# A change to a kernel

A Trainium2 kernel in raw Bass. Each change is traced through the code before it is run; then its result is given, and at the end why.

## The inputs

From the reference program:

~~~python
kernel_name = 'mk_flamingo_gated_d2_seqx_r8_6de8d7'
~~~

The reference program's inputs, by name, type and shape:

~~~text
x: float32 [16, 128, 256]
ctx_2048: float32 [16, 128, 256]
mask_Bx1x2048_fk1: float32 [16, 1, 256]
g_xattn: float32 [2]
g_ffn: float32 [2]
L0_xattn_time_decay: float32 [256]
L0_xattn_time_first: float32 [256]
L0_ffn_gate_w: float32 [704, 256]
L0_ffn_up_w: float32 [704, 256]
L0_ffn_down_w: float32 [256, 704]
L0_ffn_gate_s: float32 [704]
L0_ffn_up_s: float32 [704]
L0_ffn_down_s: float32 [256]
L1_xattn_Wq: float32 [128, 128]
L1_xattn_bq: float32 [128]
L1_xattn_Wk: float32 [128, 128]
L1_xattn_bk: float32 [128]
L1_xattn_Wv: float32 [128, 128]
L1_xattn_bv: float32 [128]
L1_ffn_Wg: float32 [256, 8]
L1_ffn_W1: float32 [8, 256, 352]
L1_ffn_W3: float32 [8, 256, 352]
L1_ffn_W2: float32 [8, 352, 256]
L1_ffn_sw1: float32 [256, 352]
L1_ffn_sw3: float32 [256, 352]
L1_ffn_sw2: float32 [352, 256]
~~~

## The kernel

This version passes the check below. Parts that the changes do not touch are left out, as marked.

~~~python
from contextlib import ExitStack
import concourse.bass as bass
from concourse import mybir
fp32 = mybir.dt.float32
bf16 = mybir.dt.bfloat16
u32 = mybir.dt.uint32
ALU = mybir.AluOpType
ACT = mybir.ActivationFunctionType
AX = mybir.AxisListType
P = 128
B, C = 16, 256
NG, GB = 4, 4
# ... lines 13 to 15 left out
HEADS, HD = 16, 8
T = 256
# ... lines 18 to 24 left out
STACK = 60
def width(i, n):
    return min(P, n - i * P)
class Chain:
    def __init__(self, eng, sem, start=0):
        self.eng, self.sem, self.start, self.n = eng, sem, start, 0
    def do(self, ins):
        ins.then_inc(self.sem, 1)
        self.n += 1
        return self.n
    def wait(self, n=None):
        self.eng.wait_ge(self.sem, self.start + (self.n if n is None else n))
def flamingo_kernel(nc, x, ctx, mask, g_xattn, g_ffn, time_decay, time_first, gate_wT, up_wT, down_wT,
                    gate_s, up_s, down_s, wqT, bq, wkT, bk, wvT, bv, Wg, W1, W3, W2, sw1, sw3, sw2, out):
    stack_scr = nc.dram_tensor("stack_scr", [B, 2, STACK * HEADS, T], bf16).ap()
    mask_scr = nc.dram_tensor("mask_scr", [9, B, T], bf16).ap()
# ... lines 41 to 46 left out
    with ExitStack() as keep:
# ... lines 48 to 51 left out
        psum = keep.enter_context(nc.psum_tensor("psum", [P, 8 * 512], fp32))
        bank = [psum[:, i * 512:(i + 1) * 512] for i in range(8)]
# ... lines 54 to 70 left out
        maskT = sb("maskT", [P, 2, B])
# ... lines 72 to 93 left out
        def alone(eng):
            eng.sem_inc(s_alone[{nc.sync: "sp", nc.vector: "dve", nc.tensor: "pe", nc.gpsimd: "pool"}[eng]], 1)
        def layer_norm_stats(ch, src, n, stats=stats, mv=mv, veps=veps):
# ... lines 97 to 104 left out
        def layer_norm_steps(ch, src, dst, n, s_var, s_rstd, nth):
            layer_norm_stats(ch, src, n).then_inc(s_var, 1)
            ch.eng.wait_ge(s_rstd, nth)
# ... lines 108 to 114 left out
        def power_step(eng, n, s_var, s_rstd, nth):
            eng.wait_ge(s_var, nth)
            eng.tensor_tensor(rstd[:, 0:n], veps[:, 0:n], neghalf[:, 0:n], ALU.pow).then_inc(s_rstd, 1)
# ... lines 118 to 144 left out
        def dve_turn4(dve, g, h, to):
            dve.wait_ge(m_z4T, 2 * g + h + 1)
            dve.tensor_copy(ZT4[:, h, GT * g:GT * (g + 1)], to).then_inc(m_zt, 1)
        with ExitStack() as part:
            wkv = part.enter_context(ExitStack())
            def sbp(name, shape, dt=fp32):
                return sb(name, shape, dt, part)
# ... lines 152 to 247 left out
            DB = [bank[6], bank[7]]
# ... lines 249 to 329 left out
            def dve_recip(dve, g, h):
                dve.wait_ge(s_den, 2 * g + h + 1)
                dve.reciprocal(DEN[:, h, :], DEN[:, h, :]).then_inc(s_rec, 1)
# ... lines 333 to 400 left out
            HALF_I = INTER - (NI - 1) * P
            HALF_T = GT // 2
            def pe_gu(pe, g, i, sides=(0, 1)):
                for side in sides:
# ... lines 405 to 408 left out
                    to, w = bank[2 * (i % 2) + side], (gw, uw)[side]
# ... lines 410 to 437 left out
            def pe_down(pe, g, j, DB, between=None):
# ... lines 439 to 442 left out
                to = [DB[f][:, j * C:(j + 1) * C] for f in range(2)]
# ... lines 444 to 451 left out
                for f in range(2):
                    rows = slice(HALF_I * f, HALF_I * (f + 1))
# ... lines 454 to 464 left out
            with nc.Block() as block:
                @block.sync
                def _(sp):
                    for primed_sem in at_one:
                        sp.sem_inc(primed_sem, 1)
                    def load_x(g, landed=s_x):
                        sp.dma_start(X[:, bass.ds(GB * g, GB), :], xt[:, bass.ds(GB * g, GB), :]).then_inc(landed, 16)
# ... lines 472 to 476 left out
                    for dst, src in ((wk[:], wkT), (wv[:], wvT)):
                        sp.dma_start(dst, src).then_inc(s_wkv, 16)
                    load_ctx(1)
                    sp.dma_start(mrow[:], mask).then_inc(s_mask, 16)
                    sp.dma_start(mfine[:], mask.rearrange("b (c t) -> (b c) t", t=B * T // P)).then_inc(s_mask, 16)
# ... lines 482 to 490 left out
                    small = [(gs[:, 0:NI - 1], gate_s[0:(NI - 1) * P].rearrange("(i p) -> p i", p=P)),
                             (us[:, 0:NI - 1], up_s[0:(NI - 1) * P].rearrange("(i p) -> p i", p=P)),
                             *[(dst[HALF_I * f:HALF_I * (f + 1), NI - 1:NI], src[(NI - 1) * P:INTER].rearrange("(p a) -> p a", a=1))
                               for dst, src in ((gs, gate_s), (us, up_s)) for f in range(2)],
# ... lines 495 to 497 left out
                    with nc.allow_non_contiguous_dma(reason="small vectors"):
                        for dst, src in small:
                            sp.dma_start(dst, src).then_inc(s_ld, 16)
# ... lines 501 to 503 left out
                    for dst, src in ((wgt[:, :, 0:NE], Wg.rearrange("(h p) e -> p h e", p=P)),
# ... lines 505 to 508 left out
                        sp.dma_start(dst, src).then_inc(s_late, 16)
                    sp.wait_ge(s_mp, 1)
                    sp.dma_start(mask_scr.rearrange("s b (c t) -> (b c) s t", t=B * T // P),
                                 mparts[:, :, :, :].rearrange("p a r t -> p (a r) t")).then_inc(s_mps, 16)
                    sp.wait_ge(s_mps, 16)
                    def mask_rows(side, lo, hi):
                        return stack_scr[:, side, (48 + lo) * HEADS:(48 + hi) * HEADS, :]
                    def same(row, n):
                        return row.unsqueeze(1).broadcast_to([B, n * HEADS, T])
                    def each(part, r):
                        return same(mask_scr[3 * part + r], 1)
                    nil = zeros[0:B, 0:T // 2].bitcast(bf16)
                    rows = [(mask_rows(0, 0, 3), same(mask_scr[0], 3)), (mask_rows(0, 3, 5), same(mask_scr[1], 2)),
# ... lines 522 to 527 left out
                    assert len(rows) == N_ROWS
                    for dst, src in rows:
                        sp.dma_start(dst, src).then_inc(s_mst, 16)
                    sp.wait_ge(s_mst, 16 * N_ROWS)
                @block.scalar
                def _(act):
# ... lines 534 to 537 left out
                    with nc.allow_non_contiguous_dma(reason="small vectors"):
                        for dst, src in chain:
                            act.dma_start(dst, src).then_inc(s_chain, 16)
# ... lines 541 to 566 left out
                    with act.Fori(0, NG - 2) as g:
# ... lines 568 to 571 left out
                def _(pool):
# ... lines 573 to 594 left out
                    pool.tensor_tensor(dw[:, :, :], dw[:, :, :], dsb[:, :].unsqueeze(1).broadcast_to([P, NI, C]),
# ... lines 596 to 599 left out
                    power_step(pool, GB, s_var2, s_rstd2, 1)
                    def pool_group(g, last):
# ... lines 602 to 607 left out
                        power_step(pool, GB, s_var2, s_rstd2, g + 2)
                        if not last:
                            pool_sums(pool, g + 2, 0)
                    with pool.Fori(0, NG - 2) as g:
# ... lines 612 to 647 left out
                def _(dve):
                    ch = Chain(dve, s_dvech)
# ... lines 650 to 661 left out
                    dve.tensor_copy(maskT[:, :, :].rearrange("p h b -> p (h b)"), bank[0][:, 0:2 * B]).then_inc(s_mT2, 1)
# ... lines 663 to 674 left out
                    ch.do(dve.tensor_scalar(wq[:], wq[:], HD ** -0.5, None, ALU.mult))
                    ch.do(dve.tensor_scalar(bqk[:, 0:1], bqk[:, 0:1], HD ** -0.5, None, ALU.mult))
# ... lines 677 to 709 left out
                    with dve.Fori(0, NG - 2) as g:
                        dve_group(Chain(dve, s_dvech, before + CH1 * g), g, False)
                    before += CH1 * (NG - 2)
                    dve_group(Chain(dve, s_dvech, before), NG - 2, True)
# ... lines 714 to 716 left out
            with ExitStack() as att:
                def sbp(name, shape, dt=fp32):
                    return sb(name, shape, dt, att)
                def semp(name):
                    return sem(name, att)
                NS = GB
                HALF = HEADS // 2
                QKA = sbp("QKA", [P, NS, 2, HALF, T], bf16)
                VP = sbp("VP", [P, NS, 2, HEADS, 32])
                MB = sbp("MB", [P, NS, T])
                Z3 = sbp("Z3", [P, T])
                QK = sbp("QK", [P, 2 * T])
                PARTS = sbp("PARTS", [P, 6, T], bf16)
                VF = sbp("VF", [P, 2, P])
                MX = sbp("MX", [P, 2, HEADS, 2])
# ... lines 732 to 738 stand in the diff
                a_qa = [semp(f"a_qa{k}") for k in range(NS)]
                a_mx = [semp(f"a_mx{k}") for k in range(NS)]
                a_dve = semp("a_dve")
                a_pool = semp("a_pool")
                a_var = semp("a_var")
                a_rstd = semp("a_rstd")
                a_z3 = semp("a_z3")
                a_proj = semp("a_proj")
                a_qk = semp("a_qk")
                a_masked = semp("a_masked")
                a_part = semp("a_part")
                a_rest = semp("a_rest")
# ... lines 751 to 754 left out
                a_red = semp("a_red")
                a_mxT = semp("a_mxT")
                a_nm = semp("a_nm")
# ... lines 758 to 763 left out
                a_ya = semp("a_ya")
                a_yo = semp("a_yo")
                a_x3 = semp("a_x3")
                a_mg = semp("a_mg")
                SBK = [bank[0], bank[1]]
                THIRDS = [n % 3 for n in range(HEADS - 1)] + [1]
                SBK3, TBK3 = bank[0:3], bank[3:6]
                def last_use(n):
# ... lines 772 to 778 stand in the diff
                    return g + (k + ahead) // GB, (k + ahead) % GB
                def pe_proj_q(pe, g, k):
                    pe.wait_ge(a_z3, GB * g + k + 1)
                    pe.matmul(MISC[:, 0:T], wq[:], Z3[:], start=True, stop=True).then_inc(a_proj, 1)
                def rows_of(h):
                    lo = 64 * (h // HALF)
                    return slice(lo, lo + STACK), h % HALF
                def head_of(n):
                    return n // 2 + HALF * (n % 2)
                def score(pe, k, n, tt, to):
# ... lines 789 to 798 stand in the diff
                def score_filled(pe, g, k, n):
                    if n == 0:
                        pe.wait_ge(a_qa[k], 32 * (g + 1))
                def score_bank(pe, g, k, n):
                    score_filled(pe, g, k, n)
                    pe.wait_ge(a_red, HEADS * (GB * g + k) + last_use(n) + 1)
                def turned_bank(pe, g, k, i, st, half):
                    b, m = GB * g + k, turned_at(i, st, half)
                    if m == 0:
                        pe.wait_ge(a_mx[k], 32 * (g + 1))
                    if later(HEADS * b + last_use(m) + 1):
                        pe.wait_ge(a_exp, HEADS * b + last_use(m) + 1)
                def pe_scores(pe, g, k, p, SBK):
                    for n in (2 * p, 2 * p + 1):
                        score_filled(pe, g, k, n)
                        if later(HEADS * (GB * g + k) + n - 1):
                            pe.wait_ge(a_red, HEADS * (GB * g + k) + n - 1)
                    for tt in range(2):
                        for n in (2 * p, 2 * p + 1):
                            last = score(pe, k, n, tt, SBK[n % 2])
                            if tt == 1:
                                last.then_inc(a_s, 1)
                def pe_scoresT(pe, g, k, i, st):
                    turned_bank(pe, g, k, i, st, 1)
                    turned_bank(pe, g, k, i, st, 0)
                    score_T(pe, k, i, st, 2)
                    score_T(pe, k, i, st, 0)
                    score_T(pe, k, i, st, 3).then_inc(a_st, 1)
                    score_T(pe, k, i, st, 1).then_inc(a_st, 1)
                def pe_both(pe, to_score, to_turn, p):
                    i, st = p // 2, p % 2
                    for n, half in ((2 * p, 1), (2 * p + 1, 0)):
                        to = SBK3[THIRDS[n]]
                        score_bank(pe, *to_score, n)
                        score(pe, to_score[1], n, 0, to)
                        turned_bank(pe, *to_turn, i, st, half)
                        score_T(pe, to_turn[1], i, st, 2 * half)
                        score(pe, to_score[1], n, 1, to).then_inc(a_s, 1)
                        score_T(pe, to_turn[1], i, st, 2 * half + 1).then_inc(a_st, 1)
                def pe_mxT(pe, g, k):
                    pe.wait_ge(a_red, HEADS * (GB * g + k + 1))
                    pe.transpose(MISC[0:2 * HEADS, 0:P], MX[:, k % 2, :, :].rearrange("p h t -> p (h t)"),
                                 ident[:]).then_inc(a_mxT, 1)
                def pe_pv(pe, g, k, i, st):
                    b = GB * g + k
                    if i == 0 and st == 0:
# ... lines 845 to 856 stand in the diff
                    for tt in range(2):
                        for grp in range(2):
                            last = pe.transpose(MISC[:, (2 * tt + grp) * P:(2 * tt + grp + 1) * P],
                                                AV[:, grp, tt * P:(tt + 1) * P], ident[:])
                    last.then_inc(a_yT, 1)
                def pe_yo(pe, b):
                    pe.wait_ge(a_ya, b + 1)
                    for tt in range(2):
                        last = pe.transpose(MISC[:, tt * P:(tt + 1) * P], YA[:, tt, :], ident[:])
                    last.then_inc(a_yo, 1)
                def dve_stats(dve, ch, b, step):
                    if step == 0:
# ... lines 869 to 874 stand in the diff
                        ch.wait()
                        dve.tensor_scalar(veps[:, 0:1], mv[:, 0:1, 1], EPS, None, ALU.add).then_inc(a_var, 1)
                LN_COUNT = lambda b: 1 if isinstance(b, int) and b < GB else b - 2
                def dve_z3(dve, b):
                    n = b if isinstance(b, int) and b < GB else 0
                    dve.wait_ge(a_rstd, LN_COUNT(b))
                    if later(b):
                        dve.wait_ge(a_proj, b)
                    dve.tensor_scalar(Z3[:], xb(b), mv[:, n, 0:1], rstd[:, n:n + 1], ALU.subtract, ALU.mult).then_inc(a_z3, 1)
                def dve_reduce(dve, g, k, n, SBK=None):
                    b, par = GB * g + k, k % 2
                    if n == 0 and later(b - 1):
                        dve.wait_ge(a_mxT, b - 1)
                    dve.wait_ge(a_s, HEADS * b + n + 1)
# ... lines 889 to 919 stand in the diff
                def part_of(r):
                    return PARTS[:, r:6 - r:5 - 2 * r, :]
                QK2 = QK[:, :].rearrange("p (c t) -> p c t", c=2)
                def act_qk(act, b):
                    act.wait_ge(a_proj, b + 1)
                    if later(b):
                        act.wait_ge(a_rest, 2 * b)
                    act.activation(QK[:, 0:T], MISC[:, 0:T], ACT.Identity, bias=bqk[:, 0:1]).then_inc(a_qk, 1)
# ... lines 928 to 935 left out
                def act_nm(act, b):
# ... lines 937 to 939 left out
                    act.activation(NM[:], MISC[0:2 * HEADS, 0:P], ACT.Copy, scale=-1.0).then_inc(a_nm, 1)
                def act_exp(act, g, k, i, st):
                    b = GB * g + k
                    n = 8 * b + 2 * i + st
                    for half in (1, 0):
                        m = turned_at(i, st, half)
                        act.wait_ge(a_st, HEADS * b + m + 1)
                        if half == 1 and later(n - 3):
                            act.wait_ge(a_pv, n - 3)
                        act.activation(PT[:, i % 2, st, 2 * half:2 * half + 2, :].rearrange("p j t -> p (j t)"),
                                       TBK3[THIRDS[m]], ACT.Exp).then_inc(a_exp, 1)
# ... lines 951 to 953 left out
                def pool_masked(pool, g, k):
                    b = GB * g + k
                    pool.wait_ge(a_cx[k], 16 * (g + 1))
                    if later(b):
                        pool.wait_ge(a_rest, 2 * b)
                    pool.tensor_tensor(QK[:, T:2 * T], KR[:, bass.ds(b, 1), :].rearrange("p b t -> p (b t)"), MB[:, k, :], ALU.mult)
                    pool.wait_ge(a_qk, b + 1)
                    pool.tensor_tensor(QK[:, 0:T], QK[:, 0:T], MB[:, k, :], ALU.mult).then_inc(a_masked, 1)
                def pool_rest(pool, b, r):
                    pool.wait_ge(a_part, 2 * b + r + 1)
                    pool.tensor_tensor(QK2 if r == 0 else part_of(2), QK2, part_of(r), ALU.subtract).then_inc(a_rest, 1)
                def pool_vp(pool, pch, g, k):
                    b = GB * g + k
                    pch.do(pool.tensor_tensor(VF[:, :, :], VR[:, bass.ds(b, 1), :, :].rearrange("p b s c -> p (b s) c"),
                                              bvb[:, :].unsqueeze(1).broadcast_to([P, 2, P]), ALU.add))
# ... lines 969 to 981 stand in the diff
                    if later(b):
                        pool.wait_ge(a_mscr, 16 * b)
                    nil = zeros[0:2 * HEADS, 0:P]
                    for r in range(2):
                        if r > 0:
                            pch.wait()
                        pch.do(pool.tensor_tensor(NP[:, r, :], NM[:], nil, ALU.add))
                        pch.wait()
                        last = pool.tensor_tensor(NM[:] if r == 0 else NP[:, 2, :], NM[:], NP[:, r, :], ALU.subtract)
                        if r == 0:
                            pch.do(last)
# ... lines 993 to 995 left out
                def sp_mask(sp, g, k):
                    sp.dma_start(MB[:, k, :], mask[bass.ds(GB * g + k, 1), :].broadcast_to([P, T])).then_inc(a_cx[k], 16)
                def sp_store(sp, g, k):
                    b = GB * g + k
                    sp.wait_ge(a_rest, 2 * b + 2)
                    alone(sp)
                    to = stack_scr[bass.ds(b, 1), :, 0:6 * P, :].rearrange("o q (r c) t -> (o c) q r t", c=P)
                    for side, block, parts in ((0, 0, (0, 3)), (1, 0, (3, 6)), (0, 3, (0, 2)), (1, 3, (4, 6)),
                                               (0, 5, (0, 1)), (1, 5, (5, 6))):
                        lo, hi = parts
                        dst, src = to[:, side, block:block + hi - lo, :], PARTS[:, lo:hi, :]
                        sp.dma_start(dst, src).then_inc(a_scr, 16)
                def sp_fill(sp, g, k):
                    b = GB * g + k
                    sp.wait_ge(a_scr, 16 * N_STORE * (b + 1))
                    alone(sp)
                    if later(b - 3):
                        sp.wait_ge(a_s, HEADS * (b - 1) + 1)
                        alone(sp)
                    scr = stack_scr[bass.ds(b, 1), :, :, :].rearrange("o q (r f h) t -> f (o r) q (h t)", f=2, h=HALF)
                    for half in range(2):
                        sp.dma_start(QKA[64 * half:64 * half + STACK, k, :, :, :].rearrange("p q h t -> p q (h t)"),
                                     scr[half]).then_inc(a_qa[k], 16)
                def sp_max_store(sp, g, k):
                    b = GB * g + k
                    sp.wait_ge(a_np, b + 1)
                    alone(sp)
                    sp.dma_start(max_scr[k % 2].rearrange("r p c -> p r c"), NP[:, :, :]).then_inc(a_mscr, 16)
                def sp_max_fill(sp, g, k):
                    sp.wait_ge(a_mscr, 16 * (GB * g + k + 1))
                    alone(sp)
                    for half in range(2):
                        lo = 64 * half + STACK - 3
                        sp.dma_start(QKA[lo:lo + 3, k, 0, :, :],
                                     max_scr[k % 2, :, HEADS * half:HEADS * (half + 1), :].rearrange("r (h t) c -> r h (t c)", t=2))\
# ... lines 1031 to 1053 stand in the diff
                DB = [bank[2], bank[3]]
                G3 = NG - 1
                LN4, TURN4 = 3, 9
                with nc.Block() as block:
                    @block.sync
                    def _(sp):
                        for k in range(GB):
                            sp_mask(sp, 0, k)
                        for b in range(AHEAD_V):
                            sp_store(sp, 0, b)
                            sp_fill(sp, 0, b)
                            if b == 0:
                                sp.wait_ge(a_masked, 1)
                                alone(sp)
# ... lines 1068 to 1070 left out
                        sp_store(sp, 0, AHEAD_V)
                        def sp_batch(g, k):
                            b = GB * g + k
                            if there(b, 3):
                                sp_fill(sp, *at(g, k, 3))
                            if there(b, 1):
                                sp_max_store(sp, *at(g, k, 1))
                            if there(b, 5):
                                sp.wait_ge(a_masked, b + 2)
                                alone(sp)
                                sp_mask(sp, *at(g, k, 5))
                            if there(b, 1):
                                sp_max_fill(sp, *at(g, k, 1))
                            if there(b, 4):
                                sp_store(sp, *at(g, k, 4))
                        for b in range(3):
                            sp_batch(0, b)
                        with sp.Fori(0, NG - 2) as g:
                            for k in range(3, 3 + GB):
                                sp_batch(*at(g, 0, k))
                        for b in range(GB * (NG - 2) + 3, B):
                            sp_batch(*divmod(b, GB))
                    @block.scalar
                    def _(act):
                        act_qk(act, 0)
                        act_part(act, 0, 0)
                        for i in range(NI):
# ... lines 1098 to 1100 left out
                            elif i > 1:
                                act_part(act, i // 2, i % 2)
                            if i in (1, 3):
                                act_qk(act, i // 2 + 1)
                        act_nm(act, 0)
                        act_qk(act, AHEAD_V)
                        act_part(act, AHEAD_V, 0)
                        act_part(act, AHEAD_V, 1)
                        act.wait_ge(s_dn, 1 + 2 * NG)
                        def slot(_, g, k, p):
                            b = GB * g + k
                            if p == 1 and there(b, -1):
                                act_av(act, b - 1)
                            if there(b):
# ... lines 1115 to 1122 stand in the diff
                    @block.gpsimd
                    def _(pool):
                        pch = Chain(pool, a_pool)
                        power_step(pool, GB, a_var, a_rstd, 1)
                        for b in range(AHEAD_V):
                            pool_masked(pool, 0, b)
                            pool_rest(pool, b, 0)
                            pool_rest(pool, b, 1)
# ... lines 1131 to 1140 stand in the diff
                        pool_masked(pool, 0, AHEAD_V)
                        pool_rest(pool, AHEAD_V, 0)
                        pool_rest(pool, AHEAD_V, 1)
                        def slot(pch, g, k, p):
# ... lines 1145 to 1156 stand in the diff
                                pool_vp(pool, pch, *at(g, k, AHEAD_V))
                        turns(pool, slot, pch, a_pool, NP_STEPS + VF_STEPS)
                    @block.tensor
                    def _(pe):
                        def project(b):
                            if b > 0:
                                pe.wait_ge(a_qk, b)
                            pe_proj_q(pe, 0, b)
                        pairs = [(b, p) for b in range(2) for p in range(8)]
                        def pair():
                            b, p = pairs.pop(0)
                            pe_scores(pe, 0, b, p, PRO)
                            if (b, p) == (1, 0):
                                pe.wait_ge(a_qk, AHEAD_V)
                                pe_mxT(pe, 0, 0)
                            if (b, p) == (1, 3):
                                pe.wait_ge(a_nm, 1)
                                pe_proj_q(pe, 0, AHEAD_V)
# ... lines 1175 to 1190 left out
                        pe.wait_ge(a_red, 2 * HEADS)
                        def slot(_, g, k, p):
                            b = GB * g + k
                            i, st = p // 2, p % 2
                            if p == 1 and there(b, -1):
                                pe_pv(pe, *at(g, k, -1), 3, st)
                            if there(b, AHEAD_S):
                                pe_both(pe, at(g, k, AHEAD_S), (g, k), p)
                            elif there(b):
                                pe_scoresT(pe, g, k, i, st)
                            if i > 0 and there(b):
                                pe_pv(pe, g, k, i - 1, st)
# ... lines 1203 to 1220 stand in the diff
                                pe_yT(pe, b - 1)
                            if p == 5 and there(b, -1):
                                pe_yo(pe, b - 1)
                            if tail(b, p) in range(TURN4, TURN4 + 2 * G3):
                                pe_turn4(pe, *divmod(tail(b, p) - TURN4, 2), SBK[(tail(b, p) - TURN4) % 2])
                        turns(pe, slot, None, None, 0)
                    @block.vector
                    def _(dve):
                        fch = Chain(dve, s_dvech, after_wkv[0])
                        ln4 = Chain(dve, m_ln)
                        ch = Chain(dve, a_dve)
                        last_of = layer_norm_stats(ch, xt_tile(0), GB)
                        last_of.then_inc(a_var, 1)
                        dve.tensor_scalar(maskG[:, :, :], maskT[:, :, :], tg[:, 1:2], None, ALU.mult).then_inc(a_mg, 1)
                        dve_z3(dve, 0)
                        def reduces(b, lo, hi):
                            for h in range(lo, hi):
                                dve_reduce(dve, 0, b, h, PRO)
                        dve_z3(dve, 1)
                        for i in range(NI):
# ... lines 1241 to 1244 left out
                            if i in (2, 4):
                                dve_z3(dve, i // 2 + 1)
                        reduces(0, 4, 16)
                        reduces(1, 0, 12)
                        dve_x2(dve, G3, DB)
                        reduces(1, 12, 16)
# ... lines 1251 to 1270 stand in the diff
                                dve_y(dve, ch, b - 1)
                            if p == 5 and there(b, -1):
                                dve_x3(dve, b - 1)
                            if tail(b, p) in range(LN4, LN4 + G3):
                                dve_statistics(ln4, tail(b, p) - LN4)
                            if tail(b, p) in range(LN4 + 1, LN4 + 1 + G3):
# ... lines 1277 to 1283 stand in the diff
            def semp(name):
                return sem(name, part)
            at_one = []
            def primed(name):
                at_one.append(semp(name))
                return at_one[-1]
# ... lines 1290 to 1360 left out
            with nc.Block() as block:
                @block.sync
                def _(sp):
                    for primed_sem in at_one:
                        sp.sem_inc(primed_sem, 1)
                    def load_w13(e, s):
                        for dst, src in ((WE1[:, s, :, :], W1), (WE3[:, s, :, :], W3)):
                            sp.dma_start(dst, src[bass.ds(e, 1), :, :].rearrange("e (h p) i -> p (e h) i", p=P))\
                              .then_inc(e_w[s], 16)
                    def load_w2(e, s):
                        sp.dma_start(WE2[:, s, 0:2, :], W2[bass.ds(e, 1), 0:2 * P, :]
                                     .rearrange("e (i p) c -> p (e i) c", p=P)).then_inc(e_w[s], 16)
                        sp.dma_start(WE2[0:EH - 2 * P, s, 2, :], W2[bass.ds(e, 1), 2 * P:EH, :]
                                     .rearrange("e p c -> (e p) c")).then_inc(e_w[s], 16)
                    def load_tokens(e, s):
                        sp.dma_start(XD[:, s, :, :], dispatched[bass.ds(CAP * e, CAP), :]
# ... lines 1377 to 1386 left out
                    with sp.Fori(0, NE // 2 - 1) as e2:
                        for s in range(2):
                            e = 2 * e2 + s
                            sp.wait_ge(e_xT, e + 1)
                            alone(sp)
                            sp.wait_ge(m_id, 2 * (e + 1))
                            alone(sp)
                            load_tokens(e + 2, s)
                            sp.wait_ge(e_gu, NH * e + NH)
                            alone(sp)
                            load_w13(e + 2, s)
                            sp.wait_ge(e_dn, 1 + 2 * (e + 1))
                            alone(sp)
# ... lines 1400 to 1404 left out
                def _(pool):
# ... lines 1406 to 1418 left out
                    for t in range(B):
                        pool.indirect_dma_start(out=dispatched, out_offset=bass.IndirectOffsetOnAxis(ap=flat_u[:, t:t + 1], axis=0),
                                                in_=Z4[:, t, :], in_offset=None).then_inc(m_scat, 16)
                    pool.wait_ge(m_stored, 16 * NG)
                    for e in range(NE):
                        s = e % 2
                        for a in range(2):
                            pool.wait_ge(e_oe, 1 + 2 * e + a + 1)
                            alone(pool)
                            pool.indirect_dma_start(out=out_rows, out_offset=bass.IndirectOffsetOnAxis(ap=to_u[:, e, a:a + 1], axis=0),
                                                    in_=OE[:, s, a, :], in_offset=None, compute_op=ALU.add).then_inc(e_sc[s], 16)
                @block.scalar
                def _(act):
                    def tanh_shared(g, i, first=False):
                        m = width(i, EH)
                        act.wait_ge(m_gu, NH * g + i + 1)
                        if not first:
                            act.wait_ge(m_h, NH * (g - 1) + i + 1)
                        act.activation(TH[0:m, i, :], bank[2 * i][0:m, :], ACT.Tanh, scale=0.5).then_inc(m_th, 1)
                    tanh_shared(0, 0, first=True)
                    tanh_shared(0, 1, first=True)
# ... lines 1440 to 1443 left out
                    tanh_shared(0, 2, first=True)
                    with act.Fori(1, NG) as g:
# ... lines 1446 to 1450 left out
                    def tanh_expert(e, i, first=False):
                        m = width(i, EH)
                        act.wait_ge(e_gu, NH * e + i + 1)
                        if not first:
# ... lines 1455 to 1467 left out
                    for i in range(NH):
                        tanh_expert(0, i, first=True)
# ... lines 1470 to 1479 left out
                def _(pe):
                    def gu_shared(g, i, side, first=False):
                        m = width(i, EH)
                        if not first and side == 0:
                            pe.wait_ge(m_h, NH * (g - 1) + i + 1)
                        for h in range(2):
                            last = pe.matmul(bank[2 * i + side][0:m, :], (wsh1, wsh3)[side][:, h, i * P:i * P + m],
                                             ZT4[:, h, bass.ds(GT * g, GT)], start=(h == 0), stop=(h == 1))
# ... lines 1488 to 1501 left out
                    for side in range(2):
                        gu_shared(0, 0, side, first=True)
                    for h in range(2):
                        pe_turn4(pe, NG - 1, h, bank[6 + h])
                    for side in range(2):
                        gu_shared(0, 1, side, first=True)
# ... lines 1508 to 1513 left out
                    gu_shared(0, 2, 0, first=True)
# ... lines 1515 to 1518 left out
                    gu_shared(0, 2, 1, first=True)
# ... lines 1520 to 1570 left out
                    def step(e2, s, last=False):
# ... lines 1572 to 1735 left out
~~~

## The check

Each version is built for the chip and then run in the instruction-level simulator with its race detector on. The run must end, and the outputs must be finite and agree with the reference within bounds. A version can fail by a data race, a semaphore race, a deadlock, NaN or inf, wrong values, a read of memory that it has not written, or a refusal by the build. The simulator fills memory that was never written with NaN and refuses most reads of bytes that still belong to an earlier tile.

## Change 1, to the kernel above

~~~diff
--- before.py
+++ after.py
@@ -732,7 +732,7 @@
                 NM = sbp("NM", [2 * HEADS, P])
                 NP = sbp("NP", [2 * HEADS, 3, P], bf16)
                 AV = sbp("AV", [P, 2, T])
-                RD = sbp("RD", [P, 2, 4, 4])
+                RD = sbp("RD", [P, 2, HEADS])
                 YA = sbp("YA", [P, 2, P])
                 maskG = sbp("maskG", [P, 2, B])
                 a_cx = [semp(f"a_cx{k}") for k in range(NS)]
@@ -772,7 +772,7 @@
                     return max(m for m in range(-HEADS, n) if THIRDS[m % HEADS] == THIRDS[n])
                 PVB, MISC = bank[6], bank[7]
                 PT = HP[:, :, :].rearrange("p (a s q) (r t) -> p a s (q r) t", a=2, s=2, r=2)
-                AHEAD_S, AHEAD_V, AHEAD_Q = 2, 3, 4
+                AHEAD_S, AHEAD_V, AHEAD_Q, AHEAD_Z = 2, 3, 4, 5
                 def xb(b):
                     return X[:, bass.ds(b, 1), :].rearrange("p b c -> p (b c)")
                 def at(g, k, ahead):
@@ -789,10 +789,14 @@
                     rows, h = rows_of(head_of(n))
                     return pe.matmul(to[:, tt * T:(tt + 1) * T], QKA[rows, k, 0, h, tt * P:(tt + 1) * P],
                                      QKA[rows, k, 1, h, :], start=True, stop=True)
-                def score_T(pe, k, i, st, j):
-                    rows, h = rows_of(4 * j + i)
-                    to = TBK3[THIRDS[turned_at(i, st, j // 2)]]
-                    return pe.matmul(to[:, (j % 2) * T:(j % 2 + 1) * T], QKA[rows, k, 1, h, st * P:(st + 1) * P],
+                def column_of(q, m):
+                    return 2 * ((m // 2) ^ (q % 2)) + m % 2
+                def turned_head(q, m):
+                    return HALF * (m // 2) + 4 * (q // 2) + column_of(q, m)
+                def score_T(pe, k, q, st, m):
+                    rows, h = rows_of(turned_head(q, m))
+                    to = TBK3[THIRDS[turned_at(q, st, m // 2)]]
+                    return pe.matmul(to[:, (m % 2) * T:(m % 2 + 1) * T], QKA[rows, k, 1, h, st * P:(st + 1) * P],
                                      QKA[rows, k, 0, h, :], start=True, stop=True)
                 def turned_at(i, st, half):
                     return 2 * (2 * i + st) + 1 - half
@@ -845,12 +849,13 @@
                         pe.wait_ge(a_vp, b + 1)
                         if later(b):
                             pe.wait_ge(a_av, b)
-                    grp = 0 if i < 3 else 1
+                    grp = i // 2
                     pe.wait_ge(a_exp, HEADS * b + turned_at(i, st, 0) + 1)
-                    for j in range(4):
+                    for m in range(4):
+                        j = column_of(i, m)
                         last = pe.matmul(PVB[32 * j:32 * j + 32, grp * T:(grp + 1) * T],
-                                         VP[:, k, st, 4 * j + i, :], PT[:, i % 2, st, j, :],
-                                         start=(i in (0, 3) and st == 0), stop=(i in (2, 3) and st == 1))
+                                         VP[:, k, st, turned_head(i, m), :], PT[:, i % 2, st, m, :],
+                                         start=(i % 2 == 0 and st == 0), stop=(i % 2 == 1 and st == 1))
                     last.then_inc(a_pv, 1)
                 def pe_yT(pe, b):
                     pe.wait_ge(a_av, b + 1)
@@ -869,6 +874,8 @@
                         ch.do(dve.bn_stats(stats[:, 0, :], xb(b)))
                     elif step == 1:
                         ch.wait()
+                        alone(dve)
+                        dve.wait_ge(a_z3, b)
                         alone(dve)
                         ch.do(dve.bn_aggr(mv[:, 0, :], stats[:, 0, :]))
                     else:
@@ -889,31 +896,20 @@
                     src = SBK[n % 2] if SBK else SBK3[THIRDS[n]]
                     dve.tensor_reduce(MX[:, par, head_of(n), :], src[:, :].rearrange("p (a s) -> p a s", a=2),
                                       axis=AX.X, op=ALU.max).then_inc(a_red, 1)
-                yt = MISC[:, :].rearrange("p (t g c) -> p t g c", t=2, g=2)
+                yt = MISC[:, :].rearrange("p (x r) -> p x r", r=2 * HD)
                 def dve_sums(dve, ch, b):
                     dve.wait_ge(a_yT, b + 1)
-                    den_a = yt[:, :, 0, :].rearrange("p t (j r) -> p t j r", j=4)[:, :, :, 0:27]\
-                        .rearrange("p t j (i r) -> p t j i r", r=9)[:, :, :, :, 8]
-                    den_b = yt[:, :, 1, :].rearrange("p t (j r) -> p t j r", j=4)[:, :, :, 8]
-                    ch.do(dve.reciprocal(RD[:, :, :, 3], den_b))
+                    ch.do(dve.tensor_tensor(RD[:, :, :], maskG[:, :, bass.ds(b, 1)].broadcast_to([P, 2, HEADS]),
+                                            yt[:, :, HD].rearrange("p (a x) -> p a x", a=2), ALU.mult))
+                def dve_y(dve, ch, b):
+                    ch.wait()
                     for tt in range(2):
-                        ch.do(dve.reciprocal(RD[:, tt, :, 0:3], den_a[:, tt]))
-                def dve_factors(dve, ch, b):
-                    ch.wait()
-                    rd = RD[:, :, :, :].rearrange("p t j i -> p t (j i)")
-                    ch.do(dve.tensor_tensor(rd, rd, maskG[:, :, bass.ds(b, 1)].broadcast_to([P, 2, HEADS]), ALU.mult))
-                def dve_y(dve, ch, b):
-                    ch.wait()
-                    for tt in range(2):
-                        dst = YA[:, tt, :].rearrange("p (j i d) -> p j i d", j=4, i=4)
-                        src = yt[:, tt, 0, :].rearrange("p (j r) -> p j r", j=4)[:, :, 0:27]\
-                            .rearrange("p j (i r) -> p j i r", r=9)[:, :, :, 0:8]
-                        ch.do(dve.tensor_tensor(dst[:, :, 0:3, :], src,
-                                                RD[:, tt, :, 0:3].unsqueeze(3).broadcast_to([P, 4, 3, 8]), ALU.mult))
-                    dst = YA[:, :, :].rearrange("p t (j i d) -> p t j i d", j=4, i=4)[:, :, :, 3, :]
-                    src = yt[:, :, 1, :].rearrange("p t (j r) -> p t j r", j=4)[:, :, :, 0:8]
-                    dve.tensor_tensor(dst, src, RD[:, :, :, 3].unsqueeze(3).broadcast_to([P, 2, 4, 8]), ALU.mult)\
-                        .then_inc(a_ya, 1)
+                        x = slice(HEADS * tt, HEADS * (tt + 1))
+                        last = dve.tensor_tensor(
+                            YA[:, tt, :].rearrange("p (i x d) -> p x i d", i=2, x=HALF),
+                            yt[:, x, 0:HD].rearrange("p (x i) d -> p x i d", i=2),
+                            RD[:, tt, :].rearrange("p (x i) -> p x i", i=2).unsqueeze(3).broadcast_to([P, HALF, 2, HD]), ALU.mult)
+                    last.then_inc(a_ya, 1)
                 def dve_x3(dve, b):
                     dve.wait_ge(a_yo, b + 1)
                     dve.tensor_tensor(xb(b), xb(b), MISC[:, 0:T], ALU.add).then_inc(a_x3, 1)
@@ -969,13 +965,11 @@
                     pch.wait()
                     if later(b - 2):
                         pool.wait_ge(a_s, HEADS * (b - 1) + 5)
-                    for st in range(2):
-                        for i in range(4):
-                            lo = 9 * i if i < 3 else 0
-                            dst = VP[:, k, st, :, :].rearrange("p (j i) c -> p j i c", i=4)[:, :, i, lo:lo + 8]
-                            src = VF[:, st, :].rearrange("p (j i d) -> p j i d", j=4, i=4)[:, :, i, :]
-                            last = pool.tensor_tensor(dst, src, maskT[:, st, bass.ds(b, 1)].unsqueeze(2)
-                                                      .broadcast_to([P, 4, 8]), ALU.mult)
+                    for i in range(2):
+                        heads = slice(HALF * i, HALF * (i + 1))
+                        last = pool.tensor_tensor(VP[:, k, :, heads, 2 * HD * i:2 * HD * i + HD],
+                                                  VF[:, :, :].rearrange("p s (h d) -> p s h d", d=HD)[:, :, heads, :],
+                                                  maskT[:, :, bass.ds(b, 1)].unsqueeze(3).broadcast_to([P, 2, HALF, HD]), ALU.mult)
                     last.then_inc(a_vp, 1)
                 def pool_np(pool, pch, b):
                     pool.wait_ge(a_nm, b + 1)
@@ -1031,23 +1025,26 @@
                           .then_inc(a_mx[k], 16)
                 def tail(b, p):
                     return 8 * (b - (B - 2)) + p if isinstance(b, int) and b >= B - 2 else None
+                def first(b):
+                    return isinstance(b, int) and b == 0
                 def there(b, ahead=0):
                     return not isinstance(b, int) or 0 <= b + ahead < B
+                FIRST_B = 3
                 def turns(eng, slot, ch, sem_, per_batch):
-                    for k in range(GB):
+                    for b in range(FIRST_B):
                         for p in range(8):
-                            slot(ch, 0, k, p)
+                            slot(ch, 0, b, p)
                     after = ch.n if ch else 0
-                    group = lambda g: Chain(eng, sem_, after + per_batch * GB * (g - 1)) if ch else None
-                    with eng.Fori(1, NG - 1) as g:
+                    group = lambda g: Chain(eng, sem_, after + per_batch * GB * g) if ch else None
+                    with eng.Fori(0, NG - 2) as g:
                         ch_g = group(g)
-                        for k in range(GB):
+                        for k in range(FIRST_B, FIRST_B + GB):
                             for p in range(8):
-                                slot(ch_g, g, k, p)
-                    ch_g = group(NG - 1)
-                    for k in range(GB):
+                                slot(ch_g, *at(g, 0, k), p)
+                    ch_g = group(NG - 2)
+                    for b in range(FIRST_B + GB * (NG - 2), B):
                         for p in range(8):
-                            slot(ch_g, NG - 1, k, p)
+                            slot(ch_g, *divmod(b, GB), p)
                     for p in range(8):
                         slot(ch_g, NG, 0, p)
                 PRO = [bank[4], bank[5]]
@@ -1115,8 +1112,10 @@
                                 act_exp(act, g, k, p // 2, p % 2)
                             if p == 0 and there(b, 1):
                                 act_nm(act, b + 1)
-                            if p == 2 and there(b, AHEAD_Q):
-                                act_qk(act, b + AHEAD_Q)
+                            if p == 2 and first(b):
+                                act_qk(act, AHEAD_Q)
+                            if p == 7 and there(b, AHEAD_Z):
+                                act_qk(act, b + AHEAD_Z)
                             if p in (3, 5) and there(b, AHEAD_Q):
                                 act_part(act, b + AHEAD_Q, p // 2 - 1)
                         turns(act, slot, None, None, 0)
@@ -1131,10 +1130,9 @@
                             if b == 0:
                                 pch.do(pool.memset(VP[:, :, :, :, :], 0.0))
                                 pch.wait()
-                                for i in range(4):
-                                    c = 9 * i + 8 if i < 3 else 8
-                                    pch.do(pool.memset(VP[:, :, :, :, :].rearrange("p s a (j i) c -> p (s a) j i c", i=4)[:, :, :, i, c],
-                                                       1.0))
+                                for i in range(2):
+                                    pch.do(pool.memset(VP[:, :, :, HALF * i:HALF * (i + 1), 2 * HD * i + HD]
+                                                       .rearrange("p s a h -> p (s a) h"), 1.0))
                                 pch.wait()
                             pool_vp(pool, pch, 0, b)
                         pool_np(pool, pch, 0)
@@ -1145,12 +1143,16 @@
                             b = GB * g + k
                             if tail(b, p) in range(LN4, LN4 + G3):
                                 pool_power4(pool, tail(b, p) - LN4)
-                            if p == 0 and there(b, AHEAD_Q):
-                                power_step(pool, 1, a_var, a_rstd, LN_COUNT(b + AHEAD_Q))
+                            if p == 0 and first(b):
+                                power_step(pool, 1, a_var, a_rstd, LN_COUNT(AHEAD_Q))
+                            if p == 0 and not first(b) and there(b, AHEAD_Q):
+                                pool_masked(pool, *at(g, k, AHEAD_Q))
                             if p == 1 and there(b, 1):
                                 pool_np(pool, pch, b + 1)
-                            if p == 2 and there(b, AHEAD_Q):
+                            if p == 2 and first(b):
                                 pool_masked(pool, *at(g, k, AHEAD_Q))
+                            if p == 3 and there(b, AHEAD_Z):
+                                power_step(pool, 1, a_var, a_rstd, LN_COUNT(b + AHEAD_Z))
                             if p in (3, 5) and there(b, AHEAD_Q):
                                 pool_rest(pool, b + AHEAD_Q, p // 2 - 1)
                             if p == 7 and there(b, AHEAD_V):
@@ -1203,18 +1205,22 @@
                             elif p == 0 and there(b, -1):
                                 pe_pv(pe, *at(g, k, -1), 3, st)
                             if p == 0 and there(b, 1):
-                                if isinstance(b, int) and b < 2:
-                                    pe.wait_ge(a_qk, AHEAD_V + 1 + b)
+                                if there(b, AHEAD_Q):
+                                    pe.wait_ge(a_qk, b + AHEAD_Q)
                                 else:
                                     pe.wait_ge(a_x3, b - 1)
                                 pe_mxT(pe, *at(g, k, 1))
-                            if p == 1 and there(b, AHEAD_Q):
-                                pe.wait_ge(a_nm, b + 2)
+                            if p == 1 and first(b):
+                                pe.wait_ge(a_nm, 2)
                                 pe_proj_q(pe, *at(g, k, AHEAD_Q))
+                            if p == 6 and there(b, AHEAD_Z):
+                                if first(b):
+                                    pe.wait_ge(a_qk, AHEAD_Z)
+                                else:
+                                    pe.wait_ge(a_x3, b)
+                                pe_proj_q(pe, *at(g, k, AHEAD_Z))
                             if p == 3 and there(b, -1):
-                                if there(b, AHEAD_Q):
-                                    pe.wait_ge(a_qk, b + AHEAD_Q + 1)
-                                elif there(b, 1):
+                                if there(b, 1):
                                     pe.wait_ge(a_nm, b + 2)
                                 else:
                                     pe.wait_ge(a_x3, b - 1)
@@ -1251,20 +1257,23 @@
                         dve.wait_ge(a_mg, 1)
                         def slot(ch, g, k, p):
                             b = GB * g + k
-                            if p == 0 and there(b, AHEAD_Q):
-                                dve_stats(dve, ch, b + AHEAD_Q, 0)
+                            if p == 0 and first(b):
+                                for step in range(3):
+                                    dve_stats(dve, ch, AHEAD_Q, step)
+                            if p == 2 and there(b, AHEAD_Z):
+                                dve_stats(dve, ch, b + AHEAD_Z, 0)
                             if there(b, AHEAD_S):
                                 dve_reduce(dve, *at(g, k, AHEAD_S), 2 * p)
-                            if p == 0 and there(b, AHEAD_Q):
-                                dve_stats(dve, ch, b + AHEAD_Q, 1)
-                            if p == 1 and there(b, AHEAD_Q):
-                                dve_z3(dve, b + AHEAD_Q)
-                            if p == 4 and there(b, -1):
-                                dve_factors(dve, ch, b - 1)
+                            if p == 2 and there(b, AHEAD_Z):
+                                dve_stats(dve, ch, b + AHEAD_Z, 1)
+                            if p == 1 and first(b):
+                                dve_z3(dve, AHEAD_Q)
+                            if p == 5 and there(b, AHEAD_Z):
+                                dve_z3(dve, b + AHEAD_Z)
                             if there(b, AHEAD_S):
                                 dve_reduce(dve, *at(g, k, AHEAD_S), 2 * p + 1)
-                            if p == 0 and there(b, AHEAD_Q):
-                                dve_stats(dve, ch, b + AHEAD_Q, 2)
+                            if p == 2 and there(b, AHEAD_Z):
+                                dve_stats(dve, ch, b + AHEAD_Z, 2)
                             if p == 3 and there(b, -1):
                                 dve_sums(dve, ch, b - 1)
                             if p == 4 and there(b, -1):
@@ -1277,7 +1286,7 @@
                                 dve_normalise(dve, tail(b, p) - LN4 - 1)
                             if tail(b, p) in range(TURN4, TURN4 + 2 * G3):
                                 dve_turn4(dve, *divmod(tail(b, p) - TURN4, 2), SBK[(tail(b, p) - TURN4) % 2])
-                        turns(dve, slot, ch, a_dve, 2 + 3 + 1 + 2)
+                        turns(dve, slot, ch, a_dve, 2 + 1)
         with ExitStack() as part:
             def sbp(name, shape, dt=fp32):
                 return sb(name, shape, dt, part)
~~~

### Trace

1. Hunks in order.
 - `RD` becomes `[P, 2, HEADS]`.
 - `AHEAD_Z = 5` is added.
 - `column_of`/`turned_head` are added; `score_T` takes `(q, m)`.
 - `pe_pv` uses `grp = i // 2` and new `start`/`stop` on `PVB` (bank 6).
 - `dve_stats` step 1 gains `dve.wait_ge(a_z3, b)` and one `alone`.
 - `dve_sums`/`dve_y` are rewritten and `dve_factors` removed (`yt` on `MISC`, bank 7; `RD`, `YA`).
 - `pool_vp` places V at columns `2*HD*i`; the ones memsets follow suit.
 - `turns` is peeled as 3 + 4·2 + 5 batches.
 - ACT: `act_qk` moves to p == 7 with `AHEAD_Z`.
 - Pool: `power_step` and `pool_masked` are moved.
 - PE: `pe_proj_q` moves to p == 6, and the waits before `pe_mxT` and `pe_yT` change.
 - DVE: the statistics and `dve_z3` move; the per-batch chain count is 2 + 1.

2. Do the heads still cover 0..15? With q = 0, m = 0..3 gives heads 0, 1, 10, 11; q = 1 gives 2, 3, 8, 9; q = 2 gives 4, 5, 14, 15; q = 3 gives 6, 7, 12, 13. Every head appears once. `m // 2` decides the row half, which is what `rows_of` and `turned_at(q, st, m // 2)` use. `act_exp` writes `PT[:, i % 2, st, 2 * half:2 * half + 2]`, and `pe_pv` reads `PT[:, i % 2, st, m]`: same index.

3. Do two heads share a column block correctly? In grp 0, j = 0 receives head 0 (q = 0) and head 8 (q = 1, m = 2). Head 0 uses VP columns 0..7 with ones at 8; head 8 uses 16..23 with ones at 24. The rest is zero from `memset(VP..., 0.0)`. Accumulation therefore keeps them apart. The start at i = 0 and i = 2, st = 0 is the first matmul of its quadrant and group. The i = 2 start clears bits over the whole bank by quadrant, as the Trainium skill's PSUM page says, but clears no data, and grp 0 has ended at i = 1, st = 1. This closes.

4. Output layout. After `pe_yT`, the column is (2·tt + grp)·128 + 32·j + r. In units of 16, x = 16·tt + 2·(4·grp + j) + i, and the head is 8·i + 4·grp + j. `dve_y` splits x as `(x i)` and writes `(i x d)`, which agrees.

5. What is in `RD`? The new line is `tensor_tensor(RD, maskG..., yt[:, :, HD]..., ALU.mult)`. `yt[:, :, HD]` is the ones column's product, which is the softmax denominator. The old code took `dve.reciprocal(...)` of that same column before multiplying by `maskG`; both reciprocals are removed and none is added in the diff. `dve_y` then multiplies the numerator by `RD`. The result is numerator × denominator × mask rather than numerator / denominator × mask. `act_av` is left out but unchanged, and the old code took reciprocals after it, so no inverse can be there. With the maximum subtracted and T = 256, the denominator can be far from 1. The values are finite and wrong unless the gate in `tg` is tiny; the gate's values are not printed. That is one fault, seen only at the output comparison.

6. The DVE chain. In b = 0, statistics of batch 4 give 2 and of batch 5 give 2, with no sums. In b = 1 and 2, 2 + 1 each. In the loop, batches 3..10 all satisfy `there(b, 5)` (10 + 5 = 15), so each makes 3, matching `2 + 1`. `group(NG - 2)` starts at after + 3·8. Consistent.

7. Statistics. Step 1 for batch 5 waits `a_z3 >= 5`, met by z3 of 0..4; z3(4) is issued at p == 1 of b = 0 and step 1 at p == 2. No cycle arises. `a_var` counts 1, 2, 3 for the group, batch 4 and batch 5, and `LN_COUNT(5) = 3`. `rstd` is overwritten only after `a_var`, which follows the `a_z3` wait. Sound.

8. Who uses `MISC` in turn? PE writes it by `pe_mxT(b+1)` at p0, `pe_yT(b-1)` at p3, `pe_yo(b-1)` at p5 and `pe_proj_q(b+5)` at p6, and at b = 0 also by `pe_proj_q(4)` at p1. Its readers are `act_nm`, `dve_sums`/`dve_y`, `dve_x3` and `act_qk(b+5)` at p7, and at b = 0 also `act_qk(4)` at p2. Each writer must wait for the preceding reader.
 - p3: `a_nm >= b + 2`, that is, `act_nm(b+1)`. Right.
 - p5: `a_ya >= b`, after `dve_y`. Right.
 - p6: `a_x3 >= b`, after `dve_x3(b-1)`; for b = 0, `a_qk >= 5`, after `act_qk(4)`. Right.
 - p0: `pe.wait_ge(a_qk, b + AHEAD_Q)`, that is, b + 4. This needs numbers.

9. Counting `a_qk`: `act_qk(n)` raises it to n + 1. The ACT prologue makes batches 0, 1, 2, 3, so 4. In b = 0, p2 makes batch 4 (5) and p7 makes batch 5 (6). At b = 0, p0 waits for 4, which is right. At b = 1, p0 waits for 5, met already by `act_qk(4)`; the last projection into `MISC` was batch 5 at p6 of b = 0, whose reader makes 6. At a middle trip, b = 6, the wait is 10, while the reader `act_qk(10)` makes 11. At b = 11 the wait is 15 and the reader of batch 15 makes 16. The wait is one short for every b from 1 to 11.

10. Could another wait order it? Before `pe_mxT(2)` at b = 1, PE waits `a_red >= 48`, raised by DVE reductions of batch 2, which do not depend on `act_qk(5)`. `pe_both` at p0 waits `a_exp` at most 16·1 + last_use(1) + 1 = 16, since last_use(1) = -1. ACT issues that exponential in slot p7 before `act_qk(5)`, so it says nothing of what follows. `pe_pv(0, 3, 0)` waits only `a_exp >= 14`. The `a_mx[1]` and `a_qa[3]` waits reach SP work resting on projections 1 and 3. `act_nm(2)` follows `act_qk(5)` on ACT but waits for `a_mxT` itself, so PE does not wait for it. Nothing orders the two.

11. Consequence: `pe.transpose(MISC[0:2 * HEADS, 0:P], ...)` writes bank 7 while `act.activation(QK[:, 0:T], MISC[:, 0:T], ...)` may still read it, on the same bytes. The PSUM page also makes a PE write beside a ScalarE read in one bank and quadrant a collision.

12. Weighing. Two faults stand: the unordered access to `MISC`, first at b = 1, present on every schedule as a missing edge, and the denominator multiplied rather than divided. The race detector meets the first during the run, before any comparison of outputs. The forecast is a data race on `MISC` between `act_qk(b+4)` and `pe_mxT(b+1)`, with wrong values as the next candidate.

Verdict before the run: it fails with a data race (chance of passing: 3 in 100).

### Result

The version failed with a data race.

~~~text
PsumBankConflict: PSUM bank conflict (core 0): PE WRITE(psum) and the earlier Activation READ(psum) both use PSUM bank 7, partitions 0-31, and nothing orders them: the earlier instruction is Activation instruction #118 and engine PE is only synchronized with Activation instructions through #117.
Prior Instruction I-1866 : ACT Activation wait:S[a_rest]>=10 out=[dt.float32@QK_set:[[512, 128], [1, 256]]] in=[dt.float32@psum_set+3584:[[4096, 128], [1, 256]], dt.float32@bqk_set:[[2, 128], [1, 1]], 1, 0] func=ActivationFunctionType.Identity  update:S[a_qk]++1
Current Instruction I-3520 :  PE Matmult wait:S[a_red]>=48 out=[dt.float32@psum_set+3584:[[4096, 32], [1, 128]]] in=[dt.float32@ident_set:[[128, 128], [1, 128]], dt.float32@MX_set:[[64, 128], [1, 32]]] start_tensor_calc=True stop_tensor_calc=True is_transpose=True tile_size=(128, 32) tile_position=(0, 0)  update:S[a_mxT]++1
~~~

## Trying a fix

Steps 8 to 11 found this: I-1866 is `act_qk(5)`, counted by `a_qk` as 6, while `pe_mxT(2)`, I-3520, waits only for 5. PE needs one more except at b = 0. Step 5's lost reciprocal in `dve_sums` also needs restoring.

~~~diff
--- before.py
+++ after.py
@@ -900,6 +900,8 @@
                 def dve_sums(dve, ch, b):
                     dve.wait_ge(a_yT, b + 1)
-                    ch.do(dve.tensor_tensor(RD[:, :, :], maskG[:, :, bass.ds(b, 1)].broadcast_to([P, 2, HEADS]),
-                                            yt[:, :, HD].rearrange("p (a x) -> p a x", a=2), ALU.mult))
+                    ch.do(dve.reciprocal(RD[:, :, :], yt[:, :, HD].rearrange("p (a x) -> p a x", a=2)))
+                    ch.wait()
+                    ch.do(dve.tensor_tensor(RD[:, :, :], RD[:, :, :],
+                                            maskG[:, :, bass.ds(b, 1)].broadcast_to([P, 2, HEADS]), ALU.mult))
                 def dve_y(dve, ch, b):
                     ch.wait()
@@ -1207,5 +1209,5 @@
                             if p == 0 and there(b, 1):
                                 if there(b, AHEAD_Q):
-                                    pe.wait_ge(a_qk, b + AHEAD_Q)
+                                    pe.wait_ge(a_qk, b + AHEAD_Q + (0 if first(b) else 1))
                                 else:
                                     pe.wait_ge(a_x3, b - 1)
@@ -1287,5 +1289,5 @@
                             if tail(b, p) in range(TURN4, TURN4 + 2 * G3):
                                 dve_turn4(dve, *divmod(tail(b, p) - TURN4, 2), SBK[(tail(b, p) - TURN4) % 2])
-                        turns(dve, slot, ch, a_dve, 2 + 1)
+                        turns(dve, slot, ch, a_dve, 2 + 2)
         with ExitStack() as part:
             def sbp(name, shape, dt=fp32):
~~~

At b = 1 to 11 PE now waits for `act_qk(b + 4)`, issued in the slot before and not dependent on `pe_mxT(b + 1)`, so no cycle arises. At b = 0 the count stays 4. The reciprocal adds one chain step to every looped batch, hence 2 + 2. The risks are a left-out line that rests on the old order, or a later race hidden by this one; both look small. Chance of passing: 82 in 100.

The patched version passed the check.

The run confirms that the patched version has neither the conflict on bank 7 nor wrong values; it was not run on a chip. The wait hunk cures the missing edge and adds no more order than `MISC` needs. PE gives up starting `pe_mxT(b + 1)` before `act_qk(b + 4)` has read. One reciprocal per batch returns, though the change removed them all. No run tested the reciprocal and its chain count alone, so their need rests on the code.

## Why change 1 failed

The message reports that nothing orders the PE write to bank 7 after the Activation read. The rule behind it is on the Trainium skill's PSUM page: a TensorE write and a ScalarE read in one bank and quadrant at the same time collide, and the hardware does not arbitrate. On a chip an overlap would raise `PSUM_COLLISION` and corrupt the read; not run.

Before change 1 the reader ran at p2, and from b = 1 the p3 wait `pe.wait_ge(a_qk, b + AHEAD_Q + 1)` covered it.

The trace in hindsight. The forecast was right about the data race. Step 9 decided it by counting `a_qk` against the moved reader, and step 10 excluded the other waits; the result bears out both. Step 10's claim that `act_nm(2)` "waits for `a_mxT` itself" and step 5's claim about `act_av` rest on left-out lines.

Step 5's second fault, the denominator multiplied rather than inverted, stands in the printed lines. The patched version does not have it: it restores a `dve.reciprocal` in `dve_sums`. The failing run stopped at the conflict, and the one try mended both faults, so no run showed the wrong values.

To carry over. When a reader of a shared PSUM bank is moved to a later slot, recount the semaphore value of the newest such reader at each later writer of the bank, and check whether a removed wait was the one that covered it.
